# A change to a kernel

A Trainium2 kernel in raw Bass. Each change is traced through the code before it is run; then its result is given, and at the end why.

## The inputs

From the reference program:

~~~python
kernel_name = 'mk_adaln_ffn_d2_seqx_r4_0d8ace'
~~~

The reference program's inputs, by name, type and shape:

~~~text
x: float32 [128, 64, 1024]
itok_B_0_15: int32 [128]
itok_B_6_15: int32 [128]
L0_cond_weights: float32 [16, 64, 64]
L0_ffn_W_base: float32 [1024, 1024]
L0_ffn_b_base: float32 [1024]
L0_ffn_W_router: float32 [8, 1024]
L0_ffn_A: float32 [8, 16, 1024]
L0_ffn_B: float32 [8, 1024, 16]
L1_cond_base_weight: float32 [1024, 1024]
L1_cond_base_bias: float32 [1024]
L1_cond_lora_A_w: float32 [32, 16, 1024]
L1_cond_lora_B_w: float32 [32, 1024, 16]
L1_ffn_weight: float32 [1024, 1024]
L1_ffn_bias: float32 [1024]
L1_ffn_input_scale: float32 [1]
L1_ffn_weight_scale: float32 [1]
~~~

## The kernel

This version passes the check below. Parts that the changes do not touch are left out, as marked.

~~~python
from contextlib import ExitStack
import numpy as np
import concourse.bass as bass
from concourse import mybir
F32 = mybir.dt.float32
F32R = mybir.dt.float32r
BF16 = mybir.dt.bfloat16
U32 = mybir.dt.uint32
I32 = mybir.dt.int32
ALU = mybir.AluOpType
ACT = mybir.ActivationFunctionType
AXIS = mybir.AxisListType
P = 128
BATCH, CH, D = 128, 64, 1024
TILES = BATCH * CH // P
PER_TILE = P // CH
KC = D // P
HALF = 512
EXPERTS, RANK = 8, 16
ER = EXPERTS * RANK
LORA_SCALE = 2.0
LORAS = 32
LR = PER_TILE * RANK
G0_START = (0, 392, 776)
G0_WIDTH = (392, 384, 384)
G0_OUT = (ER + EXPERTS, 0, 0)
G0_COL = (0, 256, 640)
W0_COLS = ER + EXPERTS + D
G1_BASE = (320, 352, 352)
G1_COL = (0, 320, 672)
G1_AT = tuple(LR + c for c in G1_COL)
W1_COLS = LR + D
STACK = 3 * LR + 2
ROUND_C = 1.5 * 2.0 ** 20
MIN_NORMAL = 2.0 ** -6
OVERFLOW_C = float(np.float32(2.0 ** 127 / 235.0))
WQ_COLS = 256
WQ_PIECES = D * D // P // WQ_COLS
WQ_FIRST_TILE = 2
WQ_STEPS = 6
PREP_TILES = WQ_FIRST_TILE + WQ_PIECES
POOL_PIECES_A_TILE = 2
RING = 4
UNROLLED = -(-PREP_TILES // RING) * RING
def pairs_to(t):
    return (t + 1) // 2 + 1
def wq_piece(t):
    return t - WQ_FIRST_TILE if WQ_FIRST_TILE <= t < PREP_TILES else None
def build(nc, x, ids0, ids1, wc, m0, b0, b_base, w1t, base_bias, a1, b1, wf, bias2, s_in, s_w, out):
    x_t = x.rearrange("b c t -> (b c) t").rearrange("(n p) t -> n p t", p=P)
    out_t = out.rearrange("b c t -> (b c) t").rearrange("(n p) t -> n p t", p=P)
    x1_dram = nc.dram_tensor("x1_scratch", (TILES, P, D), F32, kind="Internal").ap()
    x1t_dram = nc.dram_tensor("x1t_scratch", (TILES, P, D), F32, kind="Internal").ap()
    a1_dram = nc.dram_tensor("a1_split", (LORAS, P, 2 * KC * RANK), F32, kind="Internal").ap()
    b1_dram = nc.dram_tensor("b1_split", (LORAS * RANK, 2, D), F32, kind="Internal").ap()
    bias_dram = nc.dram_tensor("bias_split", (2, D), F32, kind="Internal").ap()
    b1_ids = b1_dram.rearrange("(i r) s n -> i r s n", r=RANK)
    with ExitStack() as whole:
        def sb(name, shape, dt, stack=whole):
            return stack.enter_context(nc.sbuf_tensor(name, shape, dt))
        def sem(name):
            return whole.enter_context(nc.semaphore(name))
        bank_g = whole.enter_context(nc.psum_tensor("bank_g", [P, 3, 512], F32))
        bank_t = whole.enter_context(nc.psum_tensor("bank_t", [P, 512], F32))
        bank_y = whole.enter_context(nc.psum_tensor("bank_y", [P, 4, 512], F32))
        y_of = (bank_y[:, 2:4, :], bank_y[:, 0:2, :])
        bank_f, bank_l = bank_y[:, 0:2, :], bank_y[:, 2:4, :]
        w1h = sb("w1h", [P, KC * W1_COLS], F32R)
        w1l = sb("w1l", [P, KC * W1_COLS], F32R)
        w1h_k = w1h[:, :].rearrange("p (k n) -> p k n", k=KC)
        w1l_k = w1l[:, :].rearrange("p (k n) -> p k n", k=KC)
        wq = sb("wq", [P, KC, D], BF16)
        slot_mask = sb("slot_mask", [P, LR], F32)
        ids0_sb = sb("ids0_sb", [1, BATCH], I32)
        ids1_sb = sb("ids1_sb", [1, BATCH], I32)
        s_in_sb = sb("s_in_sb", [P, 1], F32)
        s_w_sb = sb("s_w_sb", [P, 1], F32)
        inv_in = sb("inv_in", [P, 1], F32)
        inv_w = sb("inv_w", [P, 1], F32)
        s_out = sb("s_out", [P, 1], F32)
        ones = sb("ones", [P, 1], F32)
        ring = sb("ring", [P, RING, D], F32)
        xbuf, x1buf = ring[:, 0:2, :], ring[:, 2:4, :]
        st_h = sb("st_h", [P, D], F32R)
        st_l = sb("st_l", [P, D], F32R)
        raw = sb("raw", [P, 2, HALF], F32)
        a_raw = raw[:, :, :].rearrange("p b (j c) -> p b j c", j=PER_TILE)
        s_ids = sem("s_ids")
        s_const = sem("s_const")
        mask_set = sem("mask_set")
        ones_set = sem("ones_set")
        s_scale = sem("s_scale")
        with ExitStack() as p1:
            w0h = sb("w0h", [P, KC, W0_COLS], F32R, p1)
            w0l = sb("w0l", [P, KC, W0_COLS], F32R, p1)
            b0h = sb("b0h", [P, D], F32R, p1)
            b0l = sb("b0l", [P, D], F32R, p1)
            x1_blocks = sb("x1_blocks", [P, D], F32, p1)
            wpair = sb("wpair", [P, RING, CH], F32, p1)
            b_base_sb = sb("b_base_sb", [P, D], F32, p1)
            hw = sb("hw", [P, ER], F32, p1)
            hw_parts = sb("hw_parts", [P, 2, ER], F32, p1)
            hwt = sb("hwt", [P, 2, P], F32R, p1)
            wq_val = sb("wq_val", [P, 2, WQ_COLS], F32, p1)
            wq_pow = sb("wq_pow", [P, WQ_COLS], F32, p1)
            wq_nan = wq_pow[:, :].bitcast(BF16)[:, 0:WQ_COLS]
            negmax = sb("negmax", [P, 1], F32, p1)
            esum = sb("esum", [P, 1], F32, p1)
            rsum = sb("rsum", [P, 1], F32, p1)
            top_sum = sb("top_sum", [P, 1], F32, p1)
            top_inv = sb("top_inv", [P, 1], F32, p1)
            expo = sb("expo", [P, EXPERTS], F32, p1)
            probs = sb("probs", [P, 2 * EXPERTS], F32, p1)
            sorted8 = sb("sorted8", [P, 8], F32, p1)
            to_replace = sb("to_replace", [P, 8], F32, p1)
            without_top = sb("without_top", [P, 2 * EXPERTS], F32, p1)
            top_probs = sb("top_probs", [P, EXPERTS], F32, p1)
            wq_raw = wq[:, :, :].rearrange("p k n -> p (k n)").bitcast(F32).rearrange("p (q n) -> p q n", n=HALF)
            stage = [wq_raw[:, q, :] for q in range(KC)]
            stage += [ring[:, RING - 1, q * HALF:(q + 1) * HALF] for q in range(2)]
            stage += [x1_blocks[:, q * HALF:(q + 1) * HALF] for q in range(2)]
            slots = len(stage)
            x_loaded = [sem(f"x_loaded{r}") for r in range(RING)]
            wc_loaded = [sem(f"wc_loaded{r}") for r in range(RING)]
            stage_loaded = [sem(f"stage_loaded{q}") for q in range(slots)]
            w0_hi = sem("w0_hi")
            w0_lo = sem("w0_lo")
            b_base_loaded = sem("b_base_loaded")
            y_ps = sem("y_ps")
            st_ps = [sem(f"st_ps{h}") for h in range(2)]
            st_used = [sem(f"st_used{h}") for h in range(2)]
            hi_done = [sem(f"hi_done{h}") for h in range(2)]
            lo_done = [sem(f"lo_done{h}") for h in range(2)]
            h_ps = sem("h_ps")
            negmax_done = sem("negmax_done")
            exp_done = sem("exp_done")
            rsum_done = sem("rsum_done")
            probs_done = sem("probs_done")
            sorted_done = sem("sorted_done")
            replace_done = sem("replace_done")
            top_sum_done = sem("top_sum_done")
            top_inv_done = sem("top_inv_done")
            without_done = sem("without_done")
            top_done = sem("top_done")
            hw_done = sem("hw_done")
            hw_turned = sem("hw_turned")
            hw_hi_done = sem("hw_hi_done")
            hw_lo_done = sem("hw_lo_done")
            hwt_done = [sem(f"hwt_done{e}") for e in range(2)]
            acc_ps = [sem(f"acc_ps{g}") for g in range(3)]
            xb_done = sem("xb_done")
            x1_done = [sem(f"x1_done{g}") for g in range(3)]
            blocks_done = sem("blocks_done")
            blocks_stored = sem("blocks_stored")
            x1_stored = sem("x1_stored")
            pool_loaded = [sem(f"pool_loaded{b}") for b in range(2)]
            pool_hi = sem("pool_hi")
            pool_lo = sem("pool_lo")
            split_stored = sem("split_stored")
            wq_loaded = [sem(f"wq_loaded{b}") for b in range(2)]
            wq_scaled = sem("wq_scaled")
            wq_step = sem("wq_step")
            w0_units = [("w", g, k) for g in range(2) for k in range(KC)]
            w0_units += [("b", h, 0) for h in range(2)]
            w0_units += [("w", 2, k) for k in range(KC)]
            w0_need = (KC, 2 * KC, len(w0_units))
            def w0_places(unit):
                kind, g, k = unit
                if kind == "b":
                    cols = slice(g * HALF, (g + 1) * HALF)
                    return b0[:, cols], HALF, b0h[:, cols], b0l[:, cols]
                cols = slice(G0_START[g], G0_START[g] + G0_WIDTH[g])
                return m0[k * P:(k + 1) * P, cols], G0_WIDTH[g], w0h[:, k, cols], w0l[:, k, cols]
            pool_units = [("A", u, 0) for u in range(LORAS // 4)]
            pool_units += [("B", r, h) for r in range(LORAS * RANK // P) for h in range(2)]
            pool_units += [("C", 0, 0)]
            tables = len(pool_units)
            pool_units += [("W", k, g) for k in range(KC) for g in range(3)]
            def pool_places(n):
                kind, u, v = pool_units[n]
                if kind == "A":
                    src = a1[4 * u:4 * u + 4].rearrange("i p c -> p i c")
                    to = [a1_dram[4 * u:4 * u + 4, :, s * P:(s + 1) * P].rearrange("i p c -> p i c") for s in range(2)]
                elif kind == "B":
                    src = b1[u * P:(u + 1) * P, v * HALF:(v + 1) * HALF]
                    to = [b1_dram[u * P:(u + 1) * P, s, v * HALF:(v + 1) * HALF] for s in range(2)]
                elif kind == "C":
                    src = base_bias.rearrange("(p c) -> p c", p=P)
                    to = [bias_dram[s].rearrange("(p c) -> p c", p=P) for s in range(2)]
                    cols = slice(n * HALF, n * HALF + D // P)
                    return src, D // P, w1h[:, cols], w1l[:, cols], to
                else:
                    cols = slice(G1_AT[v], G1_AT[v] + G1_BASE[v])
                    src = w1t[u * P:(u + 1) * P, G1_COL[v]:G1_COL[v] + G1_BASE[v]]
                    return src, G1_BASE[v], w1h_k[:, u, cols], w1l_k[:, u, cols], None
                cols = slice(n * HALF, (n + 1) * HALF)
                return src, HALF, w1h[:, cols], w1l[:, cols], to
            def pool_pieces(t):
                return range(POOL_PIECES_A_TILE * t, min(POOL_PIECES_A_TILE * (t + 1), len(pool_units)))
            def wq_place(u):
                per = D // WQ_COLS
                return u // per, slice(u % per * WQ_COLS, (u % per + 1) * WQ_COLS)
        with ExitStack() as p2:
            obuf = sb("obuf", [P, 2, D], F32, p2)
            b_stack = [sb(f"b_stack{b}", [STACK, D], F32R, p2) for b in range(2)]
            h_masked = sb("h_masked", [P, LR], F32, p2)
            h_parts = sb("h_parts", [P, 2, LR], F32, p2)
            ht = sb("ht", [STACK, P], F32R, p2)
            val = sb("val", [P, D], F32, p2)
            power = sb("power", [P, D], F32, p2)
            rounded = sb("rounded", [P, D], BF16, p2)
            nan_or_0 = sb("nan_or_0", [P, D], BF16, p2)
            rq = sb("rq", [P, D], BF16, p2)
            rqt = sb("rqt", [P, D], BF16, p2)
            bias2_sb = sb("bias2_sb", [P, D], F32, p2)
            x1_loaded = [sem(f"x1_loaded{b}") for b in range(2)]
            a_loaded = [sem(f"a_loaded{b}") for b in range(2)]
            b_loaded = [sem(f"b_loaded{b}") for b in range(2)]
            slot_done = sem("slot_done")
            bias2_loaded = sem("bias2_loaded")
            bias_rows = sem("bias_rows")
            h1_ps = sem("h1_ps")
            turned_loaded = [sem(f"turned_loaded{b}") for b in range(2)]
            masked_done = sem("masked_done")
            h_hi_done = sem("h_hi_done")
            ht_ones = sem("ht_ones")
            h_turned = sem("h_turned")
            h_lo_done = sem("h_lo_done")
            ht_done = [sem(f"ht_done{e}") for e in range(2)]
            r_ps = [sem(f"r_ps{g}") for g in range(3)]
            val_done = [sem(f"val_done{g}") for g in range(3)]
            power_done = sem("power_done")
            scaled_done = sem("scaled_done")
            shifted_done = sem("shifted_done")
            rounded_done = sem("rounded_done")
            nan_done = sem("nan_done")
            rq_done = sem("rq_done")
            rqt_in = sem("rqt_in")
            rqt_last_in = [sem(f"rqt_last_in{n}") for n in range(2)]
# ... lines 240 to 243 left out
            def turned(operand, h):
                return operand[:, h * HALF:(h + 1) * HALF].rearrange("p (k a j) -> p k a j", k=KC // 2, a=4)
            def in_blocks(tile, h):
                ordered = tile.rearrange("p (a k j) -> p k a j", a=4, k=KC)
                return ordered[:, h * KC // 2:(h + 1) * KC // 2]
            moves = [[(a, q) for a in part for q in range(4)] for part in ((0,), (1, 2, 3))]
            def move_hw(engine_move, share):
                for a, q in moves[share]:
                    last = engine_move(hwt[32 * q:32 * q + 32, :, 32 * a:32 * a + 32],
                                       hw_parts[32 * a:32 * a + 32, :, 32 * q:32 * q + 32])
                last.then_inc(hwt_done[share], 1)
            def move_h(engine_move, share):
                for a in sorted({a for a, _ in moves[share]}):
                    for s, part in enumerate((0, 1, 0)):
                        last = engine_move(ht[LR * s:LR * (s + 1), 32 * a:32 * a + 32],
                                           h_parts[32 * a:32 * a + 32, part, :])
                last.then_inc(ht_done[share], 1)
            last_parts = (range(0, G1_COL[2] // P), range(G1_COL[2] // P, KC))
            rqt_last = xbuf[:, 0, 0:D // 2].bitcast(BF16)
        with nc.Block() as block:
            @block.sync
            def _(sp):
# ... lines 266 to 268 left out
                def load_cond(t, r):
                    for j in range(PER_TILE):
                        which = sp.value_load(ids0_sb[0:1, bass.ds(PER_TILE * t + j, 1)], min_val=0, max_val=15)
                        rows = slice(j * CH, (j + 1) * CH)
                        sp.dma_start(wpair[rows, r, :],
                                     wc[bass.ds(which, 1)].rearrange("a c d -> (a c) d")).then_inc(wc_loaded[r], 16)
# ... lines 275 to 292 left out
                def load_pool_piece(n):
                    src, width, _, _, _ = pool_places(n)
                    sp.dma_start(raw[:, n % 2, 0:width], src).then_inc(pool_loaded[n % 2], 16)
                def load_wq_piece(u):
                    k, cols = wq_place(u)
                    sp.dma_start(wq_val[:, u % 2, :], wf[k * P:(k + 1) * P, cols])\
                      .then_inc(wq_loaded[u % 2], 16)
# ... lines 300 to 302 left out
                def feed(t):
                    for n in pool_pieces(t):
                        feed_pool(n)
                    feed_wq(wq_piece(t - 1))
                def feed_pool(n):
                    if n is not None:
                        sp.wait_ge(pool_lo, n + 1)
                        kind = pool_units[n][0]
                        _, _, hi, lo, to = pool_places(n)
                        if to:
                            for dram, part in zip(to, (hi.bitcast(F32), lo.bitcast(F32))):
                                if kind == "A":
                                    part = part.rearrange("p (i c) -> p i c", i=4)
                                sp.dma_start(dram, part).then_inc(split_stored, 16)
                        if n + 2 < len(pool_units):
                            load_pool_piece(n + 2)
                def feed_wq(u):
                    if u is not None and u + 2 < WQ_PIECES:
                        sp.wait_ge(wq_step, WQ_STEPS * (u + 1))
                        load_wq_piece(u + 2)
                def tile(t, r, more):
                    sp.wait_ge(x1_done[2], t + 1)
                    sp.dma_start(x1_dram[bass.ds(t, 1)].rearrange("a p n -> (a p) n"),
                                 ring[:, r, :]).then_inc(x1_stored, 16)
                    sp.wait_ge(blocks_done, t + 1)
                    to = x1t_dram[bass.ds(t, 1)].rearrange("o (q i) (a m) -> a (o i) q m", i=32, a=4)
                    for a in range(4):
                        sp.dma_start(to[a], x1_blocks[32 * a:32 * a + 32, :].rearrange("i (q m) -> i q m", q=4))\
                          .then_inc(blocks_stored, 16)
                    if more:
                        sp.wait_ge(x1_stored, 16 * (t + 1))
                        sp.dma_start(ring[:, r, :], x_t[bass.ds(t + RING, 1)].rearrange("a p n -> (a p) n"))\
                          .then_inc(x_loaded[r], 16)
                        load_cond(t + RING, r)
                for t in range(UNROLLED):
                    tile(t, t % RING, True)
                    feed(t)
                with sp.Fori(UNROLLED, TILES - 2 * RING + 1, RING) as i:
                    for r in range(RING):
                        tile(i + r, r, True)
                tile(TILES - 4, 0, False)
                tile(TILES - 3, 1, False)
                def load_turned(t, b):
                    sp.dma_start(xbuf[:, b, :], x1t_dram[bass.ds(t, 1)].rearrange("a p n -> (a p) n"))\
                      .then_inc(turned_loaded[b], 16)
                def load_x1(t, b):
                    sp.dma_start(x1buf[:, b, :], x1_dram[bass.ds(t, 1)].rearrange("a p n -> (a p) n"))\
                      .then_inc(x1_loaded[b], 16)
                def adapter(row, j):
                    return sp.value_load(ids1_sb[0:1, bass.ds(PER_TILE * row + j, 1)], min_val=0, max_val=LORAS - 1)
                def load_a(which, b, j):
                    sp.dma_start(a_raw[:, b, j, :], a1_dram[bass.ds(which, 1)].rearrange("a p c -> (a p) c"))\
                      .then_inc(a_loaded[b], 16)
                def load_b(which, b, j):
                    for s, part in enumerate((0, 0, 1)):
                        row = s * LR + j * RANK
                        sp.dma_start(b_stack[b][row:row + RANK, :].bitcast(F32),
                                     b1_ids[bass.ds(which, 1), :, part, :].rearrange("a r n -> (a r) n"))\
                          .then_inc(b_loaded[b], 16)
                sp.wait_ge(s_ids, 32)
                sp.wait_ge(split_stored, 32 * tables)
                sp.wait_ge(pool_lo, len(pool_units))
                for t in range(2):
                    for j in range(PER_TILE):
                        load_a(adapter(t, j), t, j)
                tile(TILES - 2, 2, False)
                sp.wait_ge(x1_stored, 16 * (TILES - 1))
                sp.wait_ge(blocks_stored, 64 * (TILES - 1))
                load_turned(0, 0)
                load_x1(0, 0)
                tile(TILES - 1, 3, False)
                for b in range(2):
                    sp.dma_start(b_stack[b][3 * LR:STACK, :].bitcast(F32), bias_dram).then_inc(bias_rows, 16)
                load_turned(1, 1)
                for j in range(PER_TILE):
                    load_b(adapter(0, j), 0, j)
                sp.wait_ge(x1_stored, 16 * TILES)
                sp.wait_ge(blocks_stored, 64 * TILES)
                sp.dma_start(bias2_sb[:, :], bias2.partition_broadcast(P)).then_inc(bias2_loaded, 16)
                load_x1(1, 1)
                def store_out(t, b):
                    sp.wait_ge(out_done[1], t + 1)
                    sp.dma_start(out_t[bass.ds(t, 1)].rearrange("a p n -> (a p) n"), obuf[:, b, :])\
                      .then_inc(out_stored[b], 16)
                def turn_rq(to, ks):
                    cols = slice(ks.start * P, ks.stop * P)
                    return sp.dma_start_transpose(to[:, cols].rearrange("p (k n) -> p k n", n=P), rq[:, cols])
                def tile(t, b, first, lag, more):
                    if more >= 1:
                        if not first:
                            sp.wait_ge(r_ps[2], t)
                            sp.wait_ge(slot_done, t)
                        for j in range(PER_TILE):
                            which = adapter(t + 1, j)
                            if not first:
                                load_a(which, 1 - b, j)
                            load_b(which, 1 - b, j)
                    if not first:
                        sp.wait_ge(s_const, 32)
                        sp.wait_ge(rq_done, t)
                        turn_rq(rqt, range(KC)).then_inc(rqt_in, 16)
                    if lag:
                        store_out(t - 2, b)
                    if more == 2:
                        sp.wait_ge(lo_done[1], TILES + t + 1)
                        sp.wait_ge(x1b_done, t + 1)
                        load_turned(t + 2, b)
                        load_x1(t + 2, b)
                tile(0, 0, True, False, 2)
                tile(1, 1, False, False, 2)
                with sp.Fori(2, TILES - 3, 2) as i:
                    tile(i, 0, False, True, 2)
                    tile(i + 1, 1, False, True, 2)
                tile(TILES - 2, 0, False, True, 1)
                tile(TILES - 1, 1, False, True, 0)
                for n, ks in enumerate(last_parts):
                    sp.wait_ge(rq_done, TILES + n)
                    turn_rq(rqt_last, ks).then_inc(rqt_last_in[n], 16)
                store_out(TILES - 2, 0)
                store_out(TILES - 1, 1)
                for b in range(2):
                    sp.wait_ge(out_stored[b], 16 * TILES // 2)
            @block.gpsimd
            def _(pool):
                pool.memset(ones[:, :], 1.0).then_inc(ones_set, 1)
                pool.wait_ge(b_base_loaded, 16)
                def add_bias(pairs, r):
                    pool.wait_ge(y_ps, pairs)
                    pool.tensor_tensor(ring[:, r, :], ring[:, r, :], b_base_sb[:, :], ALU.add).then_inc(xb_done, 1)
                def split(n):
                    _, width, hi, lo, _ = pool_places(n)
                    piece = raw[:, n % 2, 0:width]
                    pool.wait_ge(pool_loaded[n % 2], 16 * (n // 2 + 1))
                    if n == tables:
                        pool.wait_ge(split_stored, 32 * tables)
                    pool.tensor_scalar(hi, piece, 1.0, None, ALU.mult).then_inc(pool_hi, 1)
                    pool.wait_ge(pool_hi, n + 1)
                    pool.tensor_tensor(lo, piece, hi, ALU.subtract).then_inc(pool_lo, 1)
                for t in range(UNROLLED):
                    add_bias(pairs_to(t), t % RING)
                    for n in pool_pieces(t):
                        split(n)
                with pool.Fori(UNROLLED, TILES - RING + 1, RING) as i:
                    half = pool.snap(i // 2)
                    for r in range(RING):
                        add_bias(half + pairs_to(r), r)
                one = ones[:, :].unsqueeze(2)
                def fill_slot(t, b, loads):
                    pool.wait_ge(a_loaded[b], 32 * loads)
                    if not (isinstance(t, int) and t == 0):
                        pool.wait_ge(h1_ps, t)
                    for s, w in enumerate((w1h_k, w1l_k)):
                        to = w[:, :, 0:LR].rearrange("p k (j r) -> p j k r", j=PER_TILE)
                        for j in range(PER_TILE):
                            part = a_raw[:, b, j, s * P:(s + 1) * P].rearrange("p (k r) -> p k r", r=RANK)
                            last = pool.tensor_tensor(to[:, j], part, one.to_broadcast([P, KC, RANK]), ALU.mult)
                    last.then_inc(slot_done, 1)
                pool.wait_ge(ones_set, 1)
                fill_slot(0, 0, 1)
                def tile(t, b, x1_loads, a_loads, stored):
                    if a_loads is not None:
                        fill_slot(t + 1, 1 - b, a_loads)
                    if stored is None:
                        pool.wait_ge(x1_done[2], TILES)
                        pool.wait_ge(bias2_loaded, 16)
                    pool.wait_ge(x1_loaded[b], 16 * x1_loads)
                    if stored is not None:
                        pool.wait_ge(out_stored[b], stored)
                    pool.tensor_tensor(obuf[:, b, :], x1buf[:, b, :], bias2_sb[:, :], ALU.add).then_inc(x1b_done, 1)
                tile(0, 0, 1, 1, None)
                tile(1, 1, 1, 2, None)
                with pool.Fori(2, TILES - 3, 2) as i:
                    half = pool.snap(i // 2)
                    tile(i, 0, half + 1, half + 1, 8 * i)
                    tile(i + 1, 1, half + 1, half + 2, 8 * i)
                tile(TILES - 2, 0, TILES // 2, TILES // 2, 8 * (TILES - 2))
                tile(TILES - 1, 1, TILES // 2, None, 8 * (TILES - 2))
            @block.scalar
            def _(act):
                def copy(to, source):
                    return act.activation(to, source, ACT.Copy)
                def st_hi(t, used):
                    for h in range(2):
                        act.wait_ge(st_ps[h], t + 1)
                        if used is not None:
                            act.wait_ge(st_used[h], used)
                        act.activation(st_h[:, h * HALF:(h + 1) * HALF], bank_t[:, :], ACT.Copy)\
                           .then_inc(hi_done[h], 1)
                for n, unit in enumerate(w0_units):
                    _, width, hi, _ = w0_places(unit)
                    act.wait_ge(stage_loaded[n % slots], 16 * (n // slots + 1))
                    act.activation(hi, stage[n % slots][:, 0:width], ACT.Copy,
                                   scale=LORA_SCALE if unit[0] == "b" else 1.0).then_inc(w0_hi, 1)
                    if n == 1:
                        st_hi(0, None)
                def tile(t, more):
                    act.wait_ge(negmax_done, t + 1)
                    act.activation(expo[:, :], bank_g[:, 0, ER:ER + EXPERTS], ACT.Exp, bias=negmax[:, :],
                                   accum_out=esum[:, :]).then_inc(exp_done, 1)
                    act.wait_ge(hw_lo_done, t + 1)
                    move_hw(copy, 0)
                    if more:
                        st_hi(t + 1, t + 1)
                def scale_weight(u):
                    act.wait_ge(wq_loaded[u % 2], 16 * (u // 2 + 1))
                    val = wq_val[:, u % 2, :]
                    act.activation(val, val, ACT.Copy, scale=inv_w[:, :]).then_inc(wq_scaled, 1)
                for t in range(PREP_TILES):
                    tile(t, True)
                    if t == WQ_FIRST_TILE:
                        act.wait_ge(s_scale, 3)
                    if wq_piece(t) is not None:
                        scale_weight(wq_piece(t))
                with act.Fori(PREP_TILES, TILES - 3, 2) as i:
                    tile(i, True)
                    tile(i + 1, True)
                tile(TILES - 2, True)
                tile(TILES - 1, False)
                def turned_hi(t, b, loads):
                    act.wait_ge(turned_loaded[b], 16 * loads)
                    for h in range(2):
                        act.wait_ge(st_used[h], TILES + t)
                        act.activation(turned(st_h[:, :], h), in_blocks(xbuf[:, b, :], h), ACT.Copy)\
                           .then_inc(hi_done[h], 1)
                turned_hi(0, 0, 1)
                def tile(t, b, lag, loads):
                    act.wait_ge(h_lo_done, t + 1)
                    move_h(copy, 0)
                    if loads is not None:
                        turned_hi(t + 1, 1 - b, loads)
                    if lag:
                        act.wait_ge(rounded_done, t)
                    for g in range(3):
                        act.wait_ge(r_ps[g], t + 1)
                        at = LR if g == 0 else 0
                        act.activation(val[:, G1_COL[g]:G1_COL[g] + G1_BASE[g]],
                                       bank_g[:, g, at:at + G1_BASE[g]], ACT.Copy, scale=inv_in[:, :])\
                           .then_inc(val_done[g], 1)
                tile(0, 0, False, 1)
                tile(1, 1, True, 2)
                with act.Fori(2, TILES - 3, 2) as i:
                    half = act.snap(i // 2)
                    tile(i, 0, True, half + 1)
                    tile(i + 1, 1, True, half + 2)
                tile(TILES - 2, 0, True, TILES // 2)
                tile(TILES - 1, 1, True, None)
            @block.vector
            def _(dve):
                dve.memset(probs[:, :], -1.0).then_inc(probs_done, 1)
                dve.memset(to_replace[:, :], -1.0).then_inc(replace_done, 1)
                dve.memset(slot_mask[:, :], 0.0).then_inc(mask_set, 1)
                dve.wait_ge(mask_set, 1)
                for j in range(PER_TILE):
                    dve.memset(slot_mask[j * CH:(j + 1) * CH, j * RANK:(j + 1) * RANK], 1.0).then_inc(mask_set, 1)
                def turn_y(t, r, pairs, h):
                    if h == 0:
                        dve.wait_ge(y_ps, pairs)
                        if not (isinstance(t, int) and t == 0):
                            dve.wait_ge(lo_done[1], t)
                    else:
                        dve.wait_ge(lo_done[0], t + 1)
                    blocks = y_of[r % 2].rearrange("p j (s k i) -> p k (j s) i", s=2, k=KC)
                    ks = slice(h * KC // 2, (h + 1) * KC // 2)
                    dve.transpose(bank_t[:, :].rearrange("p (k g i) -> p k g i", k=KC // 2, g=4),
                                  blocks[:, ks]).then_inc(st_ps[h], 1)
                def st_lo(t, h):
                    half = slice(h * HALF, (h + 1) * HALF)
                    dve.wait_ge(hi_done[h], t + 1)
                    dve.tensor_tensor(st_l[:, half], bank_t[:, :], st_h[:, half], ALU.subtract)\
                       .then_inc(lo_done[h], 1)
                for n, unit in enumerate(w0_units):
                    _, width, hi, lo = w0_places(unit)
                    dve.wait_ge(w0_hi, n + 1)
                    piece = stage[n % slots][:, 0:width]
                    if unit[0] == "b":
                        dve.scalar_tensor_tensor(lo, piece, LORA_SCALE, hi, ALU.mult, ALU.subtract).then_inc(w0_lo, 1)
                    else:
                        dve.tensor_tensor(lo, piece, hi, ALU.subtract).then_inc(w0_lo, 1)
                    if n == 1:
                        for h in range(2):
                            turn_y(0, 0, pairs_to(0), h)
                            st_lo(0, h)
                dve.wait_ge(s_const, 32)
                dve.reciprocal(inv_in[:, :], s_in_sb[:, :]).then_inc(s_scale, 1)
                dve.reciprocal(inv_w[:, :], s_w_sb[:, :]).then_inc(s_scale, 1)
                dve.tensor_tensor(s_out[:, :], s_in_sb[:, :], s_w_sb[:, :], ALU.mult).then_inc(s_scale, 1)
                dve.wait_ge(s_scale, 3)
                def turned_lo(t, b, h):
                    dve.wait_ge(hi_done[h], TILES + t + 1)
                    dve.tensor_tensor(turned(st_l[:, :], h), in_blocks(xbuf[:, b, :], h),
                                      turned(st_h[:, :], h), ALU.subtract).then_inc(lo_done[h], 1)
                def quantize_weight(u):
                    val = wq_val[:, u % 2, :]
                    power = wq_pow[:, :]
                    k, cols = wq_place(u)
                    to = wq[:, k, cols]
                    base = WQ_STEPS * u
                    dve.wait_ge(wq_scaled, u + 1)
                    dve.tensor_scalar(power.bitcast(U32), val.bitcast(U32), 0x7F800000, None, ALU.bitwise_and)\
                       .then_inc(wq_step, 1)
                    dve.wait_ge(wq_step, base + 1)
                    dve.tensor_scalar(power, power, MIN_NORMAL, ROUND_C, ALU.max, ALU.mult).then_inc(wq_step, 1)
                    dve.wait_ge(wq_step, base + 2)
                    dve.tensor_tensor(val, val, power, ALU.add).then_inc(wq_step, 1)
                    dve.wait_ge(wq_step, base + 3)
                    dve.tensor_tensor(to, val, power, ALU.subtract).then_inc(wq_step, 1)
                    dve.wait_ge(wq_step, base + 4)
                    dve.tensor_scalar(wq_nan, to, OVERFLOW_C, 0.0, ALU.mult, ALU.mult).then_inc(wq_step, 1)
                    dve.wait_ge(wq_step, base + 5)
                    dve.tensor_tensor(to, to, wq_nan, ALU.add).then_inc(wq_step, 1)
                def tile(t, r, next_pairs, blocks, more, piece=None):
                    n = t + 1
                    dve.wait_ge(h_ps, n)
                    dve.tensor_reduce(negmax[:, :], bank_g[:, 0, ER:ER + EXPERTS], AXIS.X, ALU.max, negate=True)\
                       .then_inc(negmax_done, 1)
                    dve.wait_ge(exp_done, n)
                    dve.reciprocal(rsum[:, :], esum[:, :]).then_inc(rsum_done, 1)
                    dve.max(sorted8[:, :], expo[:, :]).then_inc(sorted_done, 1)
                    dve.wait_ge(rsum_done, n)
                    dve.tensor_scalar(probs[:, 0:EXPERTS], expo[:, :], rsum[:, :], None, ALU.mult)\
                       .then_inc(probs_done, 1)
                    dve.wait_ge(sorted_done, n)
                    dve.tensor_scalar(to_replace[:, 0:2], sorted8[:, 0:2], rsum[:, :], None, ALU.mult)\
                       .then_inc(replace_done, 1)
                    dve.wait_ge(probs_done, n + 1)
                    dve.wait_ge(replace_done, n + 1)
                    dve.tensor_tensor(top_sum[:, :], to_replace[:, 0:1], to_replace[:, 1:2], ALU.add)\
                       .then_inc(top_sum_done, 1)
                    dve.match_replace(without_top[:, :], to_replace[:, :], probs[:, :], 0.0)\
                       .then_inc(without_done, 1)
                    dve.wait_ge(top_sum_done, n)
                    dve.reciprocal(top_inv[:, :], top_sum[:, :]).then_inc(top_inv_done, 1)
                    dve.wait_ge(without_done, n)
                    dve.tensor_tensor(top_probs[:, :], probs[:, 0:EXPERTS], without_top[:, 0:EXPERTS],
                                      ALU.subtract).then_inc(top_done, 1)
                    dve.wait_ge(top_done, n)
                    dve.wait_ge(top_inv_done, n)
                    gate = top_probs[:, :].unsqueeze(2).to_broadcast([P, EXPERTS, RANK])
                    dve.scalar_tensor_tensor(hw[:, :].rearrange("p (e r) -> p e r", r=RANK),
                                             bank_g[:, 0, 0:ER].rearrange("p (e r) -> p e r", r=RANK),
                                             top_inv[:, :], gate, ALU.mult, ALU.mult).then_inc(hw_done, 1)
                    hi, lo = hw_parts[:, 0, :], hw_parts[:, 1, :]
                    dve.wait_ge(hw_done, n)
                    dve.transpose(lo, hw[:, :]).then_inc(hw_turned, 1)
                    dve.wait_ge(hw_turned, n)
                    dve.tensor_copy(hi.bitcast(F32R), lo).then_inc(hw_hi_done, 1)
                    dve.wait_ge(hw_hi_done, n)
                    dve.tensor_tensor(lo, lo, hi, ALU.subtract).then_inc(hw_lo_done, 1)
                    dve.wait_ge(hw_lo_done, n)
                    move_hw(dve.tensor_copy, 1)
                    if more:
                        turn_y(n, r + 1, next_pairs, 0)
                        st_lo(n, 0)
                        turn_y(n, r + 1, next_pairs, 1)
                    else:
                        turned_lo(0, 0, 0)
                    dve.wait_ge(xb_done, n)
                    for g in range(3):
                        dve.wait_ge(acc_ps[g], n)
                        width = G0_WIDTH[g] - G0_OUT[g]
                        cols = slice(G0_COL[g], G0_COL[g] + width)
                        dve.tensor_tensor(ring[:, r, cols], bank_g[:, g, G0_OUT[g]:G0_WIDTH[g]],
                                          ring[:, r, cols], ALU.add).then_inc(x1_done[g], 1)
                        if g == 0 and more:
                            st_lo(n, 1)
                        elif g == 0:
                            turned_lo(0, 0, 1)
                    dve.wait_ge(x1_done[2], n)
                    if blocks is not None:
                        dve.wait_ge(blocks_stored, blocks)
                    dve.transpose(x1_blocks[:, :].rearrange("p (q k j) -> p k q j", q=4, k=KC),
                                  ring[:, r, :].rearrange("p (k q j) -> p k q j", q=4, k=KC)).then_inc(blocks_done, 1)
                    if piece is not None:
                        quantize_weight(piece)
                for t in range(UNROLLED):
                    tile(t, t % RING, pairs_to(t + 1), 64 * t if t else None, True, wq_piece(t))
                with dve.Fori(UNROLLED, TILES - 2 * RING + 1, RING) as i:
                    half = dve.snap(i // 2)
                    for r in range(RING):
                        tile(i + r, r, half + pairs_to(r + 1), 64 * (i + r), True)
                for t in range(TILES - RING, TILES):
                    tile(t, t % RING, pairs_to(t + 1), 64 * t, t < TILES - 1)
                def quantize(n, tiles, turned, freed, cols=slice(0, D), g=2):
                    v, w = val[:, cols], power[:, cols]
                    dve.wait_ge(val_done[g], tiles)
                    dve.tensor_scalar(w.bitcast(U32), v.bitcast(U32), 0x7F800000, None,
                                      ALU.bitwise_and).then_inc(power_done, 1)
                    dve.wait_ge(power_done, n)
                    dve.tensor_scalar(w, w, MIN_NORMAL, ROUND_C, ALU.max, ALU.mult).then_inc(scaled_done, 1)
                    dve.wait_ge(scaled_done, n)
                    dve.tensor_tensor(v, v, w, ALU.add).then_inc(shifted_done, 1)
                    dve.wait_ge(shifted_done, n)
                    dve.tensor_tensor(rounded[:, cols], v, w, ALU.subtract).then_inc(rounded_done, 1)
                    dve.wait_ge(rounded_done, n)
                    dve.tensor_scalar(nan_or_0[:, cols], rounded[:, cols], OVERFLOW_C, 0.0, ALU.mult, ALU.mult)\
                       .then_inc(nan_done, 1)
                    dve.wait_ge(nan_done, n)
                    if turned is not None:
                        dve.wait_ge(rqt_in, 16 * turned)
                    if freed is not None:
                        dve.wait_ge(f_ps[1], freed)
                    dve.tensor_tensor(rq[:, cols], rounded[:, cols], nan_or_0[:, cols], ALU.add)\
                       .then_inc(rq_done, 1)
                def finish(t, b, bank=bank_f):
                    dve.wait_ge(x1b_done, t + 1)
                    for h in range(2):
                        half = slice(h * HALF, (h + 1) * HALF)
                        dve.wait_ge(f_ps[h], t + 1)
                        dve.scalar_tensor_tensor(obuf[:, b, half], bank[:, h, :], s_out[:, :],
                                                 obuf[:, b, half], ALU.mult, ALU.add).then_inc(out_done[h], 1)
                def stack_h(t):
                    n = t + 1
                    dve.wait_ge(h1_ps, n)
                    dve.tensor_tensor(h_masked[:, :], bank_g[:, 0, 0:LR], slot_mask[:, :], ALU.mult)\
# ... lines 717 to 726 left out
                def tile(t, b, lag, more):
                    if lag >= 1:
                        quantize(t, t, *((t - 1, t - 1) if lag >= 2 else (None, None)))
                    stack_h(t)
                    if lag >= 2:
                        finish(t - 2, b)
                    if more:
                        for h in range(2):
                            turned_lo(t + 1, 1 - b, h)
# ... lines 736 to 738 left out
                tile(1, 1, 1, True)
                with dve.Fori(2, TILES - 3, 2) as i:
                    tile(i, 0, 2, True)
                    tile(i + 1, 1, 2, True)
# ... lines 743 to 749 left out
            def _(pe):
                def cond_in(pair, turned):
                    for r, loads in pair:
                        pe.wait_ge(x_loaded[r], 16 * loads)
                        pe.wait_ge(wc_loaded[r], 32 * loads)
                    if turned is not None:
                        pe.wait_ge(st_ps[1], turned)
                def cond(pair):
                    for r, _ in pair:
                        for s in range(2):
                            cols = slice(s * D // 4, (s + 1) * D // 4)
                            for q in range(4):
                                for j in range(PER_TILE):
                                    rows = slice(j * CH, (j + 1) * CH)
                                    last = pe.matmul(y_of[r % 2][32 * q:32 * q + 32, j, cols],
                                                     wpair[rows, r, 32 * s:32 * s + 32],
                                                     ring[rows, r, q * D // 4:(q + 1) * D // 4],
                                                     start=True, stop=True)
                    last.then_inc(y_ps, 1)
# ... lines 769 to 785 left out
                def tile(t, prior, pair):
                    n = t + 1
                    pe.wait_ge(lo_done[0], n)
                    for g in range(3):
                        if prior:
                            pe.wait_ge(x1_done[g], t)
                        last = bank(g, n, prior, pair if g == 1 else ())
                        if g == 0:
                            last.then_inc(h_ps, 1)
                        if g == 1 and pair:
                            cond(pair)
                    for e in range(2):
                        pe.wait_ge(hwt_done[e], n)
                    for g in range(3):
                        to = bank_g[:, g, G0_OUT[g]:G0_WIDTH[g]]
                        cols = slice(G0_COL[g], G0_COL[g] + G0_WIDTH[g] - G0_OUT[g])
                        pe.matmul(to, hwt[:, 0, :], b0h[:, cols], start=False, stop=False, skip_group_check=True)
                        pe.matmul(to, hwt[:, 0, :], b0l[:, cols], start=False, stop=False, skip_group_check=True)
                        pe.matmul(to, hwt[:, 1, :], b0h[:, cols], start=False, stop=True, skip_group_check=True)\
                          .then_inc(acc_ps[g], 1)
# ... lines 806 to 810 left out
                tile(3, True, ())
                with pe.Fori(RING, TILES - 2 * RING + 1, RING) as i:
                    loads = pe.snap(i // RING)
                    tile(i, True, [(1, loads + 1), (2, loads + 1)])
# ... lines 815 to 834 left out
                def ffn(t):
                    pe.wait_ge(rqt_in, 16 * (t + 1))
                    for h in range(2):
                        for k in range(KC):
                            last = pe.matmul(bank_f[:, h, :], rqt[:, k * P:(k + 1) * P],
                                             wq[:, k, h * HALF:(h + 1) * HALF], start=(k == 0), stop=(k == KC - 1))
                        last.then_inc(f_ps[h], 1)
                def last_ffn():
                    for n, ks in enumerate(last_parts):
                        pe.wait_ge(rqt_last_in[n], 16)
                        for h in range(2):
                            for k in ks:
                                last = pe.matmul(bank_l[:, h, :], rqt_last[:, k * P:(k + 1) * P],
                                                 wq[:, k, h * HALF:(h + 1) * HALF],
                                                 start=(k == 0), stop=(k == KC - 1))
                            if n == 1:
                                last.then_inc(f_ps[h], 1)
                def main(t, g, lag):
                    if lag:
                        pe.wait_ge(val_done[g], t)
                    else:
                        pe.wait_ge(x1_done[g], TILES)
                    last = bank(g, t + 1)
                    if g == 0:
                        last.then_inc(h1_ps, 1)
                def stacks_in(t, b, loads):
                    pe.wait_ge(b_loaded[b], 96 * loads)
                    for e in range(2):
                        pe.wait_ge(ht_done[e], t + 1)
                def add_lora(g, b):
                    at = LR if g == 0 else 0
                    pe.matmul(bank_g[:, g, at:at + G1_BASE[g]], ht[:, :],
                              b_stack[b][:, G1_COL[g]:G1_COL[g] + G1_BASE[g]],
                              start=False, stop=True, skip_group_check=True).then_inc(r_ps[g], 1)
                def operands_in(t):
                    pe.wait_ge(lo_done[0], TILES + t + 1)
                    pe.wait_ge(slot_done, t + 1)
                def tile(t, b, loads, lag):
                    operands_in(t)
                    for g in range(3):
                        main(t, g, lag)
                    if not lag:
                        pe.wait_ge(bias_rows, 32)
                        pe.wait_ge(ht_ones, 1)
                    stacks_in(t, b, loads)
                    for g in range(3):
                        add_lora(g, b)
                    if lag == 2:
                        pe.wait_ge(out_done[1], t - 1)
                    if lag:
                        ffn(t - 1)
                tile(0, 0, 1, 0)
                tile(1, 1, 1, 1)
                with pe.Fori(2, TILES - 3, 2) as i:
                    half = pe.snap(i // 2)
                    tile(i, 0, half + 1, 2)
# ... lines 891 to 903 left out
def kernel(x, itok_B_0_15, itok_B_6_15, L0_cond_weights, L0_ffn_W_base, L0_ffn_b_base, L0_ffn_W_router,
           L0_ffn_A, L0_ffn_B, L1_cond_base_weight, L1_cond_base_bias, L1_cond_lora_A_w, L1_cond_lora_B_w,
           L1_ffn_weight, L1_ffn_bias, L1_ffn_input_scale, L1_ffn_weight_scale):
    import concourse.bacc as bacc
    from concourse.bass_utils import run_bass_kernel_spmd
    def lay(a):
        return np.ascontiguousarray(a)
# ... lines 911 to 931 left out
    args = {n: nc.dram_tensor(n, a.shape, mybir.dt.from_np(a.dtype), kind="ExternalInput").ap()
            for n, a in arrays.items()}
    out = nc.dram_tensor("out", (BATCH, CH, D), F32, kind="ExternalOutput").ap()
# ... lines 935 to 938 left out
~~~

## The check

Each version is built for the chip and then run in the instruction-level simulator with its race detector on. The run must end, and the outputs must be finite and agree with the reference within bounds. A version can fail by a data race, a semaphore race, a deadlock, NaN or inf, wrong values, a read of memory that it has not written, or a refusal by the build. The simulator fills memory that was never written with NaN and refuses most reads of bytes that still belong to an earlier tile.

## Change 1, to the kernel above

~~~diff
--- before.py
+++ after.py
@@ -36,7 +36,7 @@
 OVERFLOW_C = float(np.float32(2.0 ** 127 / 235.0))
 WQ_COLS = 256
 WQ_PIECES = D * D // P // WQ_COLS
-WQ_FIRST_TILE = 2
+WQ_FIRST_TILE = 21
 WQ_STEPS = 6
 PREP_TILES = WQ_FIRST_TILE + WQ_PIECES
 POOL_PIECES_A_TILE = 2
@@ -507,13 +507,13 @@
                     act.wait_ge(wq_loaded[u % 2], 16 * (u // 2 + 1))
                     val = wq_val[:, u % 2, :]
                     act.activation(val, val, ACT.Copy, scale=inv_w[:, :]).then_inc(wq_scaled, 1)
-                for t in range(PREP_TILES):
+                for t in range(UNROLLED):
                     tile(t, True)
                     if t == WQ_FIRST_TILE:
                         act.wait_ge(s_scale, 3)
                     if wq_piece(t) is not None:
                         scale_weight(wq_piece(t))
-                with act.Fori(PREP_TILES, TILES - 3, 2) as i:
+                with act.Fori(UNROLLED, TILES - 3, 2) as i:
                     tile(i, True)
                     tile(i + 1, True)
                 tile(TILES - 2, True)
~~~

### Trace

1. The hunks, without judgement.
 - Hunk 1: `WQ_FIRST_TILE` goes from 2 to 21. It feeds `PREP_TILES`, `UNROLLED` and `wq_piece`, and so every phase-one loop bound on sync, gpsimd, scalar and vector. It moves the work on `wq_val`, `wq_pow` and `wq`, with semaphores `wq_loaded`, `wq_scaled` and `wq_step`.
 - Hunk 2: the scalar unrolled loop runs `range(UNROLLED)` instead of `range(PREP_TILES)`.
 - Hunk 2 also: the scalar `Fori` starts at `UNROLLED`.

2. Constants. TILES = 128*64/128 = 64. WQ_PIECES = 1048576/128/256 = 32. PREP_TILES goes from 34 to 53, and UNROLLED from 36 to ceil(53/4)*4 = 56. `wq_piece(t)` is t-21 for t = 21..52, so all 32 pieces fit below 56.

3. Does every engine still visit each of the 64 tiles once?
 - Sync: 0..55, then `Fori(UNROLLED, TILES - 2 * RING + 1, RING)` = (56, 57, 4), one trip of tiles 56..59, then 60, 61, 62 and 63 explicitly. The largest reload is 59+4 = 63, in bounds.
 - Vector: 0..55, the same single trip 56..59, then `range(60, 64)`.
 - Gpsimd: 0..55, then Fori(56, 61, 4) with i = 56 and 60, giving 56..63.
 - Scalar: 0..55, then Fori(56, 61, 2) with i = 56, 58, 60, giving 56..61, then 62 and 63.
 - Tensor: its printed loop starts at RING and does not use the constant.
 All counts are 64.

4. Would the old scalar bound have been a problem? From PREP_TILES = 53 with step 2 it would end at tile 61, leaving an odd count. Starting at 56 avoids that, and `if wq_piece(t) is not None` skips t = 53..55.

5. Dynamic counts at the new seam. Gpsimd at i = 56, r = 0 waits on y_ps for 28 + pairs_to(0) = 29, and pairs_to(56) = 57//2+1 = 29. At i = 60, r = 3 the value is 30+3 = 33 = pairs_to(63). Vector at i = 56, r = 3 needs pairs_to(60) = 31, and 28 + pairs_to(4) = 28+3 = 31. `blocks` is 64*56 on the first looped tile, following 64*55. They agree.

6. Can the quantizer's ring of two deadlock? Scalar and vector handle piece u at tile 21+u. Sync runs `feed_wq(wq_piece(t - 1))`, so piece u is handled at t = 22+u; it waits `wq_step` for 6*(u+1) and loads u+2.
 - First: t = 22 waits for 6, produced at the end of vector tile 21, then loads piece 2, wanted at tile 23.
 - Middle: t = 38, u = 16, waits for 102, loads 18, wanted at tile 39.
 - Last load: t = 51, u = 29, waits for 180 and loads piece 31, wanted at tile 52.
 Each load is issued before its consumer's tile and depends only on an earlier tile. The initial loads of pieces 0 and 1 are in left-out sync lines.

7. Overwrites of `wq_val`: piece u+2 lands only after all six steps of piece u, and scalar waits `wq_loaded[u % 2]` at 16*(u//2+1). Only one load per parity is outstanding, because the previous value was already consumed. Vector waits `wq_scaled` at u+1. Ordering is by completion semaphores throughout.

8. Is `inv_w` ready? Scalar reaches t == 21, inside 0..55, and waits `s_scale` for 3 before `scale_weight(0)`. Vector raises it before tile 0. Phase two's `inv_in` read on scalar follows that same wait.

9. Interaction with gpsimd pieces. There are 8+8+1+24 = 41 units, two a tile, ending at t = 20 with range(40, 41). At t = 21, range(42, 41) is empty; the last tiles likewise. `raw`, `w1h` and `w1l` keep their schedule.

10. Does later weight work collide with memory shared by scopes? `stage` aliases `wq`, but all 26 `w0_units` are read by vector before its tile 0, so a later `wq` write only widens that gap. The `p2` tensors may lie over `wq_val` and `wq_pow`, used now until tile 52. Printed early `p2` writers: the `b_stack` loads come after sync's `tile(TILES - 1, 3, False)`, which waits `x1_done[2]` for 64; `obuf` waits `x1_done[2], TILES`; scalar's `val` is later still. The vector waits in tiles 53..63 come after wq_step 192. The `ht` ones writer is left out.

11. `wq` readers: `ffn` runs after phase two's `rqt_in`, downstream of vector work following tile 52. The last piece's final add precedes eleven further vector tiles with completion waits.

12. Sizes are unchanged, and no operand is new. The program is longer, but the Trainium skill describes instruction fetch as a time cost.

13. Weighing: no fault found. The riskiest access is a late reuse of `wq_val` bytes by `p2` tensors, if they lie over it, closed for sync's loads by `sp.wait_ge(x1_done[2], t + 1)` at t = 63. What remains is the left-out lines and a one-trip `Fori`. The forecast is a pass.

Verdict before the run: it passes the check (chance of passing: 90 in 100).

### Result

The version passed the check. It also gave the right result on a Trainium2 chip.

## Why change 1 passed

A near version deadlocked:

~~~text
DeadlockException: Deadlock detected!
simulate(): machine quiescent with 16 timeline(s) still parked — deadlock:
  core 0 I-10030: parked on SemWait { wait: SyncWait { sync_type: semaphore, id: 152, ant_name: Some("hwt_done0"), wait_mode: sem_ge_imm, wait_value: Some(62), wait_reg: None }, receive_overhead_ns: 12 }
  core 0 I-2628: parked on SemWait { wait: SyncWait { sync_type: semaphore, id: 160, ant_name: Some("x1_done2"), wait_mode: sem_ge_imm, wait_value: Some(62), wait_reg: None }, receive_overhead_ns: 0 }
[cut]
~~~

From that version to this one:

~~~diff
--- before.py
+++ after.py
@@ -508,5 +508,5 @@
                     val = wq_val[:, u % 2, :]
                     act.activation(val, val, ACT.Copy, scale=inv_w[:, :]).then_inc(wq_scaled, 1)
-                for t in range(PREP_TILES):
+                for t in range(UNROLLED):
                     tile(t, True)
                     if t == WQ_FIRST_TILE:
@@ -514,5 +514,5 @@
                     if wq_piece(t) is not None:
                         scale_weight(wq_piece(t))
-                with act.Fori(PREP_TILES, TILES - 3, 2) as i:
+                with act.Fori(UNROLLED, TILES - 3, 2) as i:
                     tile(i, True)
                     tile(i + 1, True)
~~~

The scalar queue must run every tile from 0 to 63. Its loop body takes two tiles, and tiles 62 and 63 stand alone behind it, so the loop's start must be even. The first kernel started at `PREP_TILES` = 34 and covered 34..61. With `WQ_FIRST_TILE = 21`, `PREP_TILES` is 53. `act.Fori(UNROLLED, TILES - 3, 2)` starts at 56, a multiple of `RING`, and its trips 56, 58 and 60 cover 56..61.

The near version's `act.Fori(PREP_TILES, TILES - 3, 2)` has i = 53, 55, 57 and 59, covering 53..60, then goes to `tile(TILES - 2, True)`. Tile 61 is skipped. `move_hw(copy, 0)` has then raised `hwt_done[0]` 61 times. The next scalar tile waits `negmax_done` for 63, while vector is at its 62nd tile and needs `exp_done` at 62. The message shows `hwt_done0` awaited at 62, which is the tensor queue's `pe.wait_ge(hwt_done[e], n)` for tile 61, and `x1_done2` awaited at 62, which is sync's wait for the same tile. The scalar and vector waits are in the cut part, so those are likely, from the code. The deciding rule, one set of increments per tile on every queue, comes from the code.

The trace in hindsight. The forecast was right. Step 3 decided it by enumerating the scalar tiles as 0..55, 56..61, 62 and 63. Step 4 has one false phrase: from 53 "it would end at tile 61". The last trip is i = 59, so the loop ends at tile 60 and tile 61 is skipped; its conclusion that starting at 56 avoids the fault stands. The recounted numbers of steps 5, 6, 9 and 11 hold. Step 13 names reuse of `wq_val` as riskiest, though the message points to the scalar seam. Steps 6 and 10 left the first piece loads and the `ht` ones writer to unprinted lines; the pass settles both in the simulator, and the chip run gave a right result. The one-trip `Fori` doubt is settled as well.

To carry over. When a constant moves the start of a loop whose body handles several tiles, list the tiles each queue visits up to its explicit tail. With a two-tile body and the end bound used here, a start of the wrong parity skips a tile and leaves its semaphores one increment short.
